# Two chained GroupNorm and relative-position attention layers as one hand-synchronised raw-engine kernel, with split float32r score matmuls and LoRA folded into the weights

A Trainium2 kernel in raw Bass, reviewed for correctness before it was run.

## The reference

~~~python
import numpy as np
import jax
import jax.numpy as jnp
def _softmax(x, axis=-1):
    return jax.nn.softmax(x, axis=axis)
def _gelu(x):
    return jax.nn.gelu(x, approximate=True)
def _silu(x):
    return jax.nn.silu(x)
def _sigmoid(x):
    return jax.nn.sigmoid(x)
def _layernorm(x, axis=-1, eps=1e-05):
    m = jnp.mean(x, axis=axis, keepdims=True)
    v = jnp.var(x, axis=axis, keepdims=True)
    return (x - m) / jnp.sqrt(v + eps)
def _scatter_add(tgt, idx, src, axis=0):
    return tgt.at[idx].add(src)
def _segment_sum(src, seg, n):
    return jax.ops.segment_sum(src, seg, n)
kernel_name = 'mk_conv_preact_d2_conv_nhwc768_r4_aff2fd'
def setup_inputs(seed: int=0):
    np.random.seed(seed)
    _w = jnp.asarray
    def _rec_inputs():
        import jax
        import jax.numpy as jnp
        _gk = jax.random.key(seed)
        x = -0.0005963 + 1.001 * jax.random.normal(jax.random.fold_in(_gk, 1), (1, 16, 16, 192), jnp.float32)
        return x
    x = _rec_inputs()
    def _L0_conv_setup():
        import jax, jax.numpy as jnp
        import numpy as np
        B, H, W = (1, 16, 16)
        NUM_HEADS, KEY_DIM = (12, 16)
        C = NUM_HEADS * KEY_DIM
        def get_rel_pos(q_size, k_size, rel_pos):
            coords = jnp.arange(q_size)[:, None] - jnp.arange(k_size)[None, :] + (k_size - 1)
            return rel_pos[coords]
        key = jax.random.key(seed)
        ks = jax.random.split(key, 11)
        s = 0.02
        return {'x': jax.random.normal(ks[0], (B, H, W, C), jnp.float32), 'wq': jax.random.normal(ks[1], (C, C), jnp.float32) * s, 'bq': jnp.zeros((C,), jnp.float32), 'wk': jax.random.normal(ks[2], (C, C), jnp.float32) * s, 'bk': jnp.zeros((C,), jnp.float32), 'wv': jax.random.normal(ks[3], (C, C), jnp.float32) * s, 'bv': jnp.zeros((C,), jnp.float32), 'wo': jax.random.normal(ks[4], (C, C), jnp.float32) * s, 'bo': jnp.zeros((C,), jnp.float32), 'rel_pos_h': jax.random.normal(ks[5], (2 * H - 1, KEY_DIM), jnp.float32) * s, 'rel_pos_w': jax.random.normal(ks[6], (2 * W - 1, KEY_DIM), jnp.float32) * s}
    _L0_conv_all = _L0_conv_setup()
    _L0_conv_in = {k: v for k, v in _L0_conv_all.items() if k in ('wq', 'bq', 'wk', 'bk', 'wv', 'bv', 'wo', 'bo', 'rel_pos_h', 'rel_pos_w')}
    del _L0_conv_all
    def _L1_conv_setup():
        import jax, jax.numpy as jnp
        import numpy as np
        DIM = 192
        NUM_HEADS = 12
        HEAD_DIM = DIM // NUM_HEADS
        H = W = 16
        RANK = 4
        LORA_SCALING = 1.0 / RANK
        def _get_rel_pos(size, rel_pos):
            coords = jnp.arange(size)[:, None] - jnp.arange(size)[None, :] + (size - 1)
            return rel_pos[coords]
        key = jax.random.key(seed)
        ks = jax.random.split(key, 11)
        s = 0.02
        return {'x': jax.random.normal(ks[0], (1, H, W, DIM), dtype=jnp.float32), 'W_qkv': jax.random.normal(ks[1], (3 * DIM, DIM), dtype=jnp.float32) * s, 'b_qkv': jax.random.normal(ks[2], (3 * DIM,), dtype=jnp.float32) * s, 'A_q': jax.random.normal(ks[3], (RANK, DIM), dtype=jnp.float32) * s, 'B_q': jax.random.normal(ks[4], (DIM, RANK), dtype=jnp.float32) * s, 'A_v': jax.random.normal(ks[5], (RANK, DIM), dtype=jnp.float32) * s, 'B_v': jax.random.normal(ks[6], (DIM, RANK), dtype=jnp.float32) * s, 'rel_h': jax.random.normal(ks[7], (2 * H - 1, HEAD_DIM), dtype=jnp.float32) * s, 'rel_w': jax.random.normal(ks[8], (2 * W - 1, HEAD_DIM), dtype=jnp.float32) * s, 'W_proj': jax.random.normal(ks[9], (DIM, DIM), dtype=jnp.float32) * s, 'b_proj': jax.random.normal(ks[10], (DIM,), dtype=jnp.float32) * s}
    _L1_conv_all = _L1_conv_setup()
    _L1_conv_in = {k: v for k, v in _L1_conv_all.items() if k in ('W_qkv', 'b_qkv', 'A_q', 'B_q', 'A_v', 'B_v', 'rel_h', 'rel_w', 'W_proj', 'b_proj')}
    del _L1_conv_all
    return {'x': x, 'L0_conv_wq': _L0_conv_in['wq'], 'L0_conv_bq': _L0_conv_in['bq'], 'L0_conv_wk': _L0_conv_in['wk'], 'L0_conv_bk': _L0_conv_in['bk'], 'L0_conv_wv': _L0_conv_in['wv'], 'L0_conv_bv': _L0_conv_in['bv'], 'L0_conv_wo': _L0_conv_in['wo'], 'L0_conv_bo': _L0_conv_in['bo'], 'L0_conv_rel_pos_h': _L0_conv_in['rel_pos_h'], 'L0_conv_rel_pos_w': _L0_conv_in['rel_pos_w'], 'L1_conv_W_qkv': _L1_conv_in['W_qkv'], 'L1_conv_b_qkv': _L1_conv_in['b_qkv'], 'L1_conv_A_q': _L1_conv_in['A_q'], 'L1_conv_B_q': _L1_conv_in['B_q'], 'L1_conv_A_v': _L1_conv_in['A_v'], 'L1_conv_B_v': _L1_conv_in['B_v'], 'L1_conv_rel_h': _L1_conv_in['rel_h'], 'L1_conv_rel_w': _L1_conv_in['rel_w'], 'L1_conv_W_proj': _L1_conv_in['W_proj'], 'L1_conv_b_proj': _L1_conv_in['b_proj']}
def reference(x, L0_conv_wq, L0_conv_bq, L0_conv_wk, L0_conv_bk, L0_conv_wv, L0_conv_bv, L0_conv_wo, L0_conv_bo, L0_conv_rel_pos_h, L0_conv_rel_pos_w, L1_conv_W_qkv, L1_conv_b_qkv, L1_conv_A_q, L1_conv_B_q, L1_conv_A_v, L1_conv_B_v, L1_conv_rel_h, L1_conv_rel_w, L1_conv_W_proj, L1_conv_b_proj):
    import jax
    import jax.numpy as jnp
    def _L0_conv_ref(x, wq, bq, wk, bk, wv, bv, wo, bo, rel_pos_h, rel_pos_w):
        import jax, jax.numpy as jnp
        import numpy as np
        B, H, W = (1, 16, 16)
        NUM_HEADS, KEY_DIM = (12, 16)
        C = NUM_HEADS * KEY_DIM
        def get_rel_pos(q_size, k_size, rel_pos):
            coords = jnp.arange(q_size)[:, None] - jnp.arange(k_size)[None, :] + (k_size - 1)
            return rel_pos[coords]
        Bn, Hh, Ww, Cc = x.shape
        nh, kd = (NUM_HEADS, KEY_DIM)
        scale = kd ** 0.5
        def proj_heads(w, b):
            y = x @ w + b
            y = y.reshape(Bn, Hh * Ww, nh, kd).transpose(0, 2, 1, 3)
            return y.reshape(Bn * nh, Hh * Ww, kd)
        q = proj_heads(wq, bq)
        k = proj_heads(wk, bk)
        v = proj_heads(wv, bv)
        attn = jnp.einsum('bqd,bkd->bqk', q * scale, k)
        Rh = get_rel_pos(Hh, Hh, rel_pos_h)
        Rw = get_rel_pos(Ww, Ww, rel_pos_w)
        rq = q.reshape(Bn * nh, Hh, Ww, kd)
        rel_h = jnp.einsum('bhwc,hkc->bhwk', rq, Rh)
        rel_w = jnp.einsum('bhwc,wkc->bhwk', rq, Rw)
        attn = attn.reshape(Bn * nh, Hh, Ww, Hh, Ww) + rel_h[..., :, None] + rel_w[..., None, :]
        attn = jax.nn.softmax(attn.reshape(Bn * nh, Hh * Ww, Hh * Ww), axis=-1)
        out = attn @ v
        out = out.reshape(Bn, nh, Hh, Ww, kd).transpose(0, 2, 3, 1, 4).reshape(Bn, Hh, Ww, Cc)
        return out @ wo + bo
    def _L1_conv_ref(x, W_qkv, b_qkv, A_q, B_q, A_v, B_v, rel_h, rel_w, W_proj, b_proj):
        import jax, jax.numpy as jnp
        import numpy as np
        DIM = 192
        NUM_HEADS = 12
        HEAD_DIM = DIM // NUM_HEADS
        H = W = 16
        RANK = 4
        LORA_SCALING = 1.0 / RANK
        def _get_rel_pos(size, rel_pos):
            coords = jnp.arange(size)[:, None] - jnp.arange(size)[None, :] + (size - 1)
            return rel_pos[coords]
        B, h, w, dim = x.shape
        nh, hd = (NUM_HEADS, HEAD_DIM)
        scale = hd ** (-0.5)
        n = h * w
        xf = x.reshape(B, n, dim)
        qkv = xf @ W_qkv.T + b_qkv
        dq = xf @ A_q.T @ B_q.T * LORA_SCALING
        dv = xf @ A_v.T @ B_v.T * LORA_SCALING
        qkv = qkv.at[..., :dim].add(dq).at[..., 2 * dim:].add(dv)
        qkv = qkv.reshape(B, n, 3, nh, hd).transpose(2, 0, 3, 1, 4).reshape(3, B * nh, n, hd)
        q, k, v = (qkv[0], qkv[1], qkv[2])
        attn = q * scale @ jnp.swapaxes(k, -2, -1)
        Rh = _get_rel_pos(h, rel_h)
        Rw = _get_rel_pos(w, rel_w)
        r_q = q.reshape(B * nh, h, w, hd)
        bias_h = jnp.einsum('bhwc,hkc->bhwk', r_q, Rh)
        bias_w = jnp.einsum('bhwc,wkc->bhwk', r_q, Rw)
        attn = (attn.reshape(B * nh, h, w, h, w) + bias_h[:, :, :, :, None] + bias_w[:, :, :, None, :]).reshape(B * nh, n, n)
        attn = jax.nn.softmax(attn, axis=-1)
        out = (attn @ v).reshape(B, nh, h, w, hd).transpose(0, 2, 3, 1, 4).reshape(B, h, w, dim)
        return out @ W_proj.T + b_proj
    def _gn(v, G=32, eps=1e-05):
        B_, H_, W_, C_ = v.shape
        g = v.reshape(B_, H_, W_, G, C_ // G)
        m = jnp.mean(g, axis=(1, 2, 4), keepdims=True)
        s = jnp.var(g, axis=(1, 2, 4), keepdims=True)
        return ((g - m) / jnp.sqrt(s + eps)).reshape(v.shape)
    def _ln_c(v, eps=1e-06):
        m = jnp.mean(v, axis=-1, keepdims=True)
        s = jnp.var(v, axis=-1, keepdims=True)
        return (v - m) / jnp.sqrt(s + eps)
    def _ln_t(v, eps=1e-05):
        m = jnp.mean(v, axis=-1, keepdims=True)
        s = jnp.var(v, axis=-1, keepdims=True)
        return (v - m) / jnp.sqrt(s + eps)
    def _to_tokens(v):
        B_, H_, W_, C_ = v.shape
        return v.reshape(B_, H_ * W_, C_)
    def _from_tokens(t, like):
        return t.reshape(like.shape)
    x = x + _L0_conv_ref(_gn(x), L0_conv_wq, L0_conv_bq, L0_conv_wk, L0_conv_bk, L0_conv_wv, L0_conv_bv, L0_conv_wo, L0_conv_bo, L0_conv_rel_pos_h, L0_conv_rel_pos_w)
    x = x + _L1_conv_ref(_gn(x), L1_conv_W_qkv, L1_conv_b_qkv, L1_conv_A_q, L1_conv_B_q, L1_conv_A_v, L1_conv_B_v, L1_conv_rel_h, L1_conv_rel_w, L1_conv_W_proj, L1_conv_b_proj)
    return x
_drawn_inputs = setup_inputs
def setup_inputs(seed=0):
    import zlib
    import numpy as np
    out = dict(_drawn_inputs(seed))
    spreads = {'L0_conv_bq': (0.0, 0.8),
     'L0_conv_bk': (0.0, 0.8),
     'L0_conv_bv': (0.0, 0.297),
     'L0_conv_bo': (0.0, 0.1)}
    factors = {'L0_conv_wq': 4.806,
     'L0_conv_wk': 4.626,
     'L0_conv_wv': 4.274,
     'L0_conv_rel_pos_h': 8.0,
     'L0_conv_rel_pos_w': 8.0,
     'L1_conv_W_qkv': 6.584,
     'L1_conv_b_qkv': 8.0,
     'L1_conv_A_q': 8.0,
     'L1_conv_B_q': 8.0,
     'L1_conv_A_v': 8.0,
     'L1_conv_B_v': 8.0,
     'L1_conv_rel_h': 8.0,
     'L1_conv_rel_w': 8.0,
     'L1_conv_W_proj': 5.146,
     'L1_conv_b_proj': 2.79}
    for name, (base, spread) in spreads.items():
        noise = np.random.default_rng([zlib.crc32(name.encode()), seed]).standard_normal(out[name].shape)
        drawn = base * np.exp(spread * noise) if base else spread * noise
        out[name] = jnp.asarray(drawn.astype(out[name].dtype))
    for name, factor in factors.items():
        out[name] = (out[name] * factor).astype(out[name].dtype)
    return out
~~~

## The kernel

A first version; none has passed the check yet.

The kernel runs both residual attention layers on chip, with explicit semaphores among the five engines and all eight PSUM banks assigned by hand. Queries, keys and relative-position terms are split into float32r high and low parts. Selection matmuls pack these into 128-row operands, so one matmul per tile gives scores with both position biases. Scores are computed once by query rows for the maximum and once transposed for the exponent; the negated maximum enters the transposed scores as an accumulating matmul. The second layer's weights are transposed on TensorE, and the LoRA products are accumulated onto them in PSUM.

~~~python
from contextlib import ExitStack
import concourse.bass as bass
from concourse import mybir
F32 = mybir.dt.float32
F32R = mybir.dt.float32r
ALU = mybir.AluOpType
ACT = mybir.ActivationFunctionType
AX = mybir.AxisListType
LAYERS = 2
P = 128
HW = 16
T = HW * HW
TT = T // P
C = 192
CH = 96
NC = C // CH
NH = 12
D = C // NH
G4 = 4
NG = NH // G4
PAIRS = NH // 2
GROUP = C // 32
R = 2 * HW - 1
RANK = 4
EPS = 1e-5
SCALE = [float(D) ** 0.5, float(D) ** -0.5]
LORA_SCALE = 1.0 / RANK
VW = 32
def attention_layers(nc, x, wq, bq, wk, bk, wv, bv, wo, bo, rel_h0, rel_w0,
                     w_qkv, b_qkv, a_q, b_q, a_v, b_v, rel_h1, rel_w1, w_proj, b_proj, out):
    ctx = ExitStack()
    with ctx:
        def sb(name, shape, dt=F32):
            return ctx.enter_context(nc.sbuf_tensor(name, shape, dt))
        def sem(name):
            return ctx.enter_context(nc.semaphore(name))
        ident = sb("ident", [P, P])
        anti = sb("anti", [R, R])
        gavg = sb("gavg", [CH, CH])
        gdev = sb("gdev", [CH, CH])
        pow_exp = sb("pow_exp", [CH, NC])
        onehot = sb("onehot", [P, HW, HW])
        head_mask = sb("head_mask", [P, G4])
        pick_q = sb("pick_q", [P, G4, P], F32R)
        pick_k = sb("pick_k", [P, G4, 64], F32R)
        pick_rh = sb("pick_rh", [P, G4, P], F32R)
        pick_rl = sb("pick_rl", [P, G4, P], F32R)
        ones4_raw = sb("ones4_raw", [4, 2, P])
        ones4 = sb("ones4", [4, 2, P], F32R)
        wqk = [sb(f"wqk{l}", [CH + 1, NC, 2 * C]) for l in range(LAYERS)]
        wvv = [sb(f"wvv{l}", [CH + 1, NC, C]) for l in range(LAYERS)]
        wout = [sb(f"wout{l}", [P, 2, C]) for l in range(LAYERS)]
        bo_col = sb("bo_col", [CH, NC])
        bproj = sb("bproj", [P, C])
        wraw = sb("wraw", [CH, 6, C])
        wpraw = sb("wpraw", [CH, NC, C])
        lora_a = sb("lora_a", [RANK, 2, C])
        lora_b = sb("lora_b", [CH, 2, NC, RANK])
        lora_bt = sb("lora_bt", [RANK, 2, C])
        rel_raw = sb("rel_raw", [R, 4, D])
        rel_rep = sb("rel_rep", [R, 4, 8, D])
        rel_hi = sb("rel_hi", [P, LAYERS, 2 * R], F32R)
        rel_lo = sb("rel_lo", [P, LAYERS, 2 * R], F32R)
        table = [sb(f"table{l}", [P, 2, 2, R, G4], F32R) for l in range(LAYERS)]
        xin = sb("xin", [P, TT, C])
        xt = [sb(f"xt{l}", [CH, NC, T]) for l in range(LAYERS)]
        stats = sb("stats", [CH, LAYERS, NC, 6])
        mv = sb("mv", [CH, LAYERS, NC, 2])
        gmd = sb("gmd", [CH, LAYERS, 4])
        ev = sb("ev", [CH, LAYERS, NC])
        vare = sb("vare", [CH, LAYERS, NC])
        rstd = sb("rstd", [CH, LAYERS, NC])
        xn = sb("xn", [CH + 1, NC, T])
        zq = sb("zq", [P, NG, T], F32R)
        zk = sb("zk", [P, NG, T], F32R)
        va = sb("va", [P, TT, NH, VW])
        rr_hi = sb("rr_hi", [P, NG, T], F32R)
        rr_lo = sb("rr_lo", [P, NG, T], F32R)
        qs = sb("qs", [P, NH, T], F32R)
        ks = sb("ks", [P, NH, T], F32R)
        nm = sb("nm", [P, PAIRS, 4])
        nmhl = sb("nmhl", [P, PAIRS, TT, 2, 2], F32R)
        nmt = sb("nmt", [4, PAIRS, T], F32R)
        pt = sb("pt", [P, PAIRS, 2, TT, T])
        ot = sb("ot", [P, NG, T])
        rinv = sb("rinv", [P, NG, TT, G4])
        on = sb("on", [P, TT, C])
        ont = sb("ont", [P, 2, T])
        xres = sb("xres", [P, TT, C])
        res = sb("res", [P, TT, C])
        ps = ctx.enter_context(nc.psum_tensor("ps", [P, 8, 512], F32))
        ld_x, ld_wqk, ld_wv, ld_rel, ld_wo, ld_bo = (sem(n) for n in (
            "ld_x", "ld_wqk", "ld_wv", "ld_rel", "ld_wo", "ld_bo"))
        ld_qkv, ld_b1, ld_lora, ld_proj, ld_bproj, stored = (sem(n) for n in (
            "ld_qkv", "ld_b1", "ld_lora", "ld_proj", "ld_bproj", "stored"))
        zeroed, made_ident, made_anti, made_gavg, made_ones4, made_xones, made_va = (sem(n) for n in (
            "zeroed", "made_ident", "made_anti", "made_gavg", "made_ones4", "made_xones", "made_va"))
        made_gdev, made_mask, made_pick, made_rep = (sem(n) for n in (
            "made_gdev", "made_mask", "made_pick", "made_rep"))
        pick_zero, made_keys = sem("pick_zero"), sem("made_keys")
        (xt_ps, tab_ps, gn_ps, qk_ps, v_ps, rel_ps, ksel_ps, qsel_ps, s_ps, st_ps, nmt_ps, o_ps,
         oq_ps, ont_ps, y_ps, bt_ps, wt_ps, wpt_ps, xr_ps) = (sem(n) for n in (
            "xt_ps", "tab_ps", "gn_ps", "qk_ps", "v_ps", "rel_ps", "ksel_ps", "qsel_ps", "s_ps",
            "st_ps", "nmt_ps", "o_ps", "oq_ps", "ont_ps", "y_ps", "bt_ps", "wt_ps", "wpt_ps", "xr_ps"))
        (xt_sb, relhi_sb, z_hi, rr_hi_sb, ks_act, qs_act, nmt_sb, p_sb, ot_sb, ont_sb, bt_sb,
         wt_sb, wpt_sb) = (sem(n) for n in (
            "xt_sb", "relhi_sb", "z_hi", "rr_hi_sb", "ks_act", "qs_act", "nmt_sb", "p_sb", "ot_sb",
            "ont_sb", "bt_sb", "wt_sb", "wpt_sb"))
        (rello_sb, tab_sb, bn, gn, xn_sb, z_lo, v_sb, rr_lo_sb, ks_dve, qs_dve, max_sb, nm_hi,
         nm_lo, ri_sb, on_sb, x1_sb, xr_sb, res_sb) = (sem(n) for n in (
            "rello_sb", "tab_sb", "bn", "gn", "xn_sb", "z_lo", "v_sb", "rr_lo_sb", "ks_dve",
            "qs_dve", "max_sb", "nm_hi", "nm_lo", "ri_sb", "on_sb", "x1_sb", "xr_sb", "res_sb"))
        rstd_sb = sem("rstd_sb")
        GN_BANK = [4, 1]
        V_BANK = 3
        REL_BANK = 4
        K_BANK = [0, 1, 2, 3, 0, 1]
        Q_BANK = [2, 3, 4, 5, 6, 7]
        S_BANK = [0, 2]
        ST_BANK, O_BANK, NM_BANK = 4, 6, 7
        ONT_BANK = [7, 0]
        Y_BANK = 2
        ON_ROWS = [P, C - P]
        tokens = x.rearrange("b h w c -> (b h w) c").rearrange("(t p) c -> p t c", p=P)
        out_tokens = out.rearrange("b h w c -> (b h w) c").rearrange("(t p) c -> p t c", p=P)
        def row(v):
            return v.rearrange("(a n) -> a n", a=1)
        def chunks(w):
            return w.rearrange("(k p) n -> p k n", p=CH)
        block = ctx.enter_context(nc.Block())
        @block.sync
        def _(sp):
            sp.dma_start(xin[:, :, :], tokens).then_inc(ld_x, 16)
            sp.dma_start(wqk[0][0:CH, :, 0:C], chunks(wq)).then_inc(ld_wqk, 16)
            sp.dma_start(wqk[0][0:CH, :, C:2 * C], chunks(wk)).then_inc(ld_wqk, 16)
            sp.dma_start(wvv[0][0:CH, :, :], chunks(wv)).then_inc(ld_wv, 16)
            sp.dma_start(wqk[0][CH:CH + 1, 0, 0:C], row(bq)).then_inc(ld_wqk, 16)
            sp.dma_start(wqk[0][CH:CH + 1, 0, C:2 * C], row(bk)).then_inc(ld_wqk, 16)
            sp.dma_start(wvv[0][CH:CH + 1, 0, :], row(bv)).then_inc(ld_wv, 16)
            sp.dma_start(wraw[:, :, :], chunks(w_qkv)).then_inc(ld_qkv, 16)
            sp.dma_start(wpraw[:, :, :], chunks(w_proj)).then_inc(ld_proj, 16)
            sp.dma_start(wqk[1][CH:CH + 1, 0, :], row(b_qkv)[:, 0:2 * C]).then_inc(ld_b1, 16)
            sp.dma_start(wvv[1][CH:CH + 1, 0, :], row(b_qkv)[:, 2 * C:3 * C]).then_inc(ld_b1, 16)
            sp.dma_start(bproj[:, :], row(b_proj).to_broadcast([P, C])).then_inc(ld_bproj, 16)
            for s, (a, b) in enumerate(((a_q, b_q), (a_v, b_v))):
                sp.dma_start(lora_a[:, s, :], a).then_inc(ld_lora, 16)
                sp.dma_start(lora_b[:, s, :, :], chunks(b)).then_inc(ld_lora, 16)
            for t in range(TT):
                sp.wait_ge(res_sb, t + 1)
                sp.dma_start(out_tokens[:, t, :], res[:, t, :]).then_inc(stored, 16)
            sp.wait_ge(stored, 16 * TT)
        def rel_src(which, half):
            v = ps[0:64, REL_BANK + 2 * which + half, 0:8 * NG * HW]
            if which == 0:
                return v.rearrange("p (h g w) -> p g h w", g=NG, w=HW)
            return v.rearrange("p (w g h) -> p g h w", g=NG, h=HW)
        def rel_dst(tile, which, half):
            v = tile[64 * which:64 * which + 64, :, :].rearrange("p g (h w) -> p g h w", w=HW)
            return v[:, :, 8 * half:8 * half + 8, :] if which == 0 else v[:, :, :, 8 * half:8 * half + 8]
        def chunk_rows(which, g):
            m = 64 * (g + NG * which)
            return ps[m % P:m % P + 64, m // P, 0:T]
        @block.gpsimd
        def _(pool):
            pool.memset(ident[:, :], 0.0).then_inc(zeroed, 1)
            pool.wait_ge(zeroed, 1)
            pool.affine_select(out=ident[:, :], in_=ident[:, :], compare_op=ALU.not_equal, fill=1.0,
                               base=0, pattern=[[-1, P]], channel_multiplier=1).then_inc(made_ident, 1)
            pool.memset(gavg[:, :], 1.0 / GROUP).then_inc(zeroed, 1)
            pool.memset(anti[:, :], 0.0).then_inc(zeroed, 1)
            pool.wait_ge(zeroed, 3)
            pool.affine_select(out=anti[:, :], in_=anti[:, :], compare_op=ALU.not_equal, fill=1.0,
                               base=-(R - 1), pattern=[[1, R]], channel_multiplier=1).then_inc(made_anti, 1)
            gv = gavg[:, :].rearrange("p (g k) -> p g k", k=GROUP)
            pool.affine_select(out=gv, in_=gv, compare_op=ALU.is_ge, fill=0.0, base=0,
                               pattern=[[-GROUP, CH // GROUP], [0, GROUP]],
                               channel_multiplier=1).then_inc(zeroed, 1)
            pool.wait_ge(zeroed, 4)
            pool.affine_select(out=gv, in_=gv, compare_op=ALU.is_ge, fill=0.0, base=GROUP - 1,
                               pattern=[[GROUP, CH // GROUP], [0, GROUP]],
                               channel_multiplier=-1).then_inc(made_gavg, 1)
            pool.memset(pow_exp[:, :], -0.5).then_inc(zeroed, 1)
            pool.memset(onehot[:, :, :], 0.0).then_inc(zeroed, 1)
            for n, steps in enumerate(([-1, 0], [0, -1], [-1, 0], [0, -1])):
                pool.wait_ge(zeroed, 6 + n)
                pool.affine_select(out=onehot[:, :, :], in_=onehot[:, :, :], compare_op=ALU.not_equal,
                                   fill=1.0, base=-(64 + D * n), pattern=[[s_, HW] for s_ in steps],
                                   channel_multiplier=1).then_inc(zeroed, 1)
            pool.wait_ge(gn, 4)
            pool.tensor_tensor(rstd[:, 0, :], vare[:, 0, :], pow_exp[:, :], ALU.pow).then_inc(rstd_sb, 1)
            pool.memset(va[:, :, :, D:VW], 0.0).then_inc(zeroed, 1)
            pool.memset(ones4_raw[:, :, :], 1.0).then_inc(zeroed, 1)
            pool.wait_ge(zeroed, 12)
            pool.memset(va[:, :, :, D:D + 1], 1.0).then_inc(made_va, 1)
            pool.affine_select(out=ones4_raw[:, :, :], in_=ones4_raw[:, :, :],
                               compare_op=ALU.is_ge, fill=0.0, base=0, pattern=[[-2, 2], [0, P]],
                               channel_multiplier=1).then_inc(zeroed, 1)
            pool.wait_ge(zeroed, 13)
            pool.affine_select(out=ones4[:, :, :], in_=ones4_raw[:, :, :],
                               compare_op=ALU.is_ge, fill=0.0, base=1, pattern=[[2, 2], [0, P]],
                               channel_multiplier=-1).then_inc(made_ones4, 1)
            pool.wait_ge(gn, 8)
            pool.tensor_tensor(rstd[:, 1, :], vare[:, 1, :], pow_exp[:, :], ALU.pow).then_inc(rstd_sb, 1)
        @block.scalar
        def _(act):
            for n, rel in enumerate((rel_h0, rel_w0, rel_h1, rel_w1)):
                act.dma_start(rel_raw[:, n, :], rel).then_inc(ld_rel, 16)
            def copy(dst, src, scale=1.0):
                return act.activation(dst, src, ACT.Copy, scale=scale)
            act.wait_ge(xt_ps, 2)
            copy(xt[0][:, 1, :], ps[0:CH, 1, 0:T]).then_inc(xt_sb, 1)
            act.wait_ge(bn, 1)
            copy(xt[0][:, 0, :], ps[0:CH, 0, 0:T]).then_inc(xt_sb, 1)
            act.dma_start(wout[0][:, 0, :], wo[0:P, :]).then_inc(ld_wo, 16)
            act.dma_start(wout[0][0:C - P, 1, :], wo[P:C, :]).then_inc(ld_wo, 16)
            act.wait_ge(ld_rel, 64)
            for n in range(4):
                copy(rel_rep[:, n, :, :],
                     rel_raw[:, n, :].unsqueeze(1).to_broadcast([R, 8, D])).then_inc(made_rep, 1)
            act.wait_ge(made_ident, 1)
            by_head = ident[:, :].rearrange("p (s j c) -> p j s c", s=2, j=G4)
            by_pos = ident[:, :].rearrange("p (k j) -> p j k", j=G4)
            for n in range(2):
                copy(pick_k[:, :, :].rearrange("p j (s r c) -> p r j s c", s=2, r=2)[:, n],
                     by_head).then_inc(made_pick, 1)
            act.wait_ge(tab_ps, 1)
            for l in range(LAYERS):
                copy(rel_hi[:, l, :], ps[:, 2, l * 2 * R:(l + 1) * 2 * R],
                     scale=1.0 / SCALE[l]).then_inc(relhi_sb, 1)
            for n in range(2):
                copy(pick_q[:, :, 0:64].rearrange("p j (r s c) -> p r j s c", s=2, r=2)[:, n],
                     by_head).then_inc(made_pick, 1)
            copy(pick_rh[:, :, 64:96], by_pos).then_inc(made_pick, 1)
            copy(pick_rl[:, :, 96:128], by_pos).then_inc(made_pick, 1)
            act.wait_ge(zeroed, 10)
            copy(ks[64:P, :, :], onehot[64:P, :, :].rearrange("p a b -> p (a b)").unsqueeze(1)
                 .to_broadcast([64, NH, T])).then_inc(made_keys, 1)
            def key_tiles(l, p):
                act.wait_ge(ksel_ps, PAIRS * l + p + 1)
                copy(ks[0:64, 2 * p:2 * p + 2, :].rearrange("p a t -> p (a t)"),
                     ps[0:64, K_BANK[p], :]).then_inc(ks_act, 1)
            def out_columns(l, g):
                act.wait_ge(o_ps, NG * l + g + 1)
                copy(ot[:, g, :], ps[:, O_BANK, 0:T]).then_inc(ot_sb, 1)
            for l in range(LAYERS):
                if l == 1:
                    act.wait_ge(bt_ps, 1)
                    copy(lora_bt[:, :, :].rearrange("p a n -> p (a n)"), ps[0:RANK, 4, 0:2 * C],
                         scale=LORA_SCALE).then_inc(bt_sb, 1)
                    for ic in range(NC):
                        act.wait_ge(wt_ps, ic + 1)
                        copy(wqk[1][0:CH, ic, :], ps[0:CH, 5 + ic, 0:2 * C]).then_inc(wt_sb, 1)
                    act.wait_ge(wt_ps, 3)
                    copy(wvv[1][0:CH, :, :].rearrange("p k n -> p (k n)"),
                         ps[0:CH, 7, 0:2 * C]).then_inc(wt_sb, 1)
                    act.wait_ge(wpt_ps, 1)
                    copy(wout[1][:, 0, :], ps[:, 4, 0:C]).then_inc(wpt_sb, 1)
                    copy(wout[1][0:C - P, 1, :], ps[0:C - P, 4, C:2 * C]).then_inc(wpt_sb, 1)
                for which in range(2):
                    for g in range(NG):
                        act.wait_ge(qk_ps, 3 * l + (64 * (g + NG * which)) // P + 1)
                        copy((zq, zk)[which][0:64, g, :], chunk_rows(which, g)).then_inc(z_hi, 1)
                if l == 0:
                    act.dma_start(bo_col[:, :], bo.rearrange("(k p) -> p k", p=CH),
                                  allow_slow_non_contiguous=True).then_inc(ld_bo, 16)
                for which in range(2):
                    for half in range(2):
                        act.wait_ge(rel_ps, 4 * l + 2 * which + half + 1)
                        copy(rel_dst(rr_hi, which, half), rel_src(which, half)).then_inc(rr_hi_sb, 1)
                    if which == 0:
                        key_tiles(l, 0)
                        key_tiles(l, 2)
                    else:
                        key_tiles(l, 4)
                for p in (0, 2, 4):
                    act.wait_ge(qsel_ps, PAIRS * l + p + 1)
                    copy(qs[:, 2 * p:2 * p + 2, :].rearrange("p a t -> p (a t)"),
                         ps[:, Q_BANK[p], :]).then_inc(qs_act, 1)
                for p in range(PAIRS):
                    act.wait_ge(nmt_ps, PAIRS * l + p + 1)
                    copy(nmt[:, p, :], ps[0:4, NM_BANK, 0:T]).then_inc(nmt_sb, 1)
                    if p % 2 == 1 and p >= 3:
                        out_columns(l, (p - 3) // 2)
                    act.wait_ge(st_ps, PAIRS * l + p + 1)
                    act.activation(pt[:, p, :, :, :].rearrange("p a k t -> p a (k t)"),
                                   ps[:, ST_BANK:ST_BANK + 2, :], ACT.Exp,
                                   scale=SCALE[l]).then_inc(p_sb, 1)
                out_columns(l, NG - 1)
                for kc in range(2):
                    act.wait_ge(ont_ps, 2 * l + kc + 1)
                    copy(ont[0:ON_ROWS[kc], kc, :],
                         ps[0:ON_ROWS[kc], ONT_BANK[kc], 0:T]).then_inc(ont_sb, 1)
        @block.vector
        def _(dve):
            dve.memset(xn[CH:CH + 1, 0, :], 1.0).then_inc(made_xones, 1)
            dve.memset(pick_q[:, :, 64:P].bitcast(F32), 0.0).then_inc(pick_zero, 1)
            dve.memset(pick_rh[:, :, 0:64].bitcast(F32), 0.0).then_inc(pick_zero, 1)
            dve.memset(pick_rh[:, :, 96:P].bitcast(F32), 0.0).then_inc(pick_zero, 1)
            dve.memset(pick_rl[:, :, 0:96].bitcast(F32), 0.0).then_inc(pick_zero, 1)
            dve.wait_ge(made_ident, 1)
            dve.tensor_reduce(head_mask[:, :], ident[:, :].rearrange("p (s j c) -> p j s c", s=2, j=G4),
                              AX.XY, ALU.add).then_inc(made_mask, 1)
            dve.wait_ge(made_gavg, 1)
            dve.tensor_tensor(gdev[:, :], ident[0:CH, 0:CH], gavg[:, :], ALU.subtract).then_inc(made_gdev, 1)
            def key_tiles(l, p):
                dve.wait_ge(ksel_ps, PAIRS * l + p + 1)
                dve.tensor_copy(ks[0:64, 2 * p:2 * p + 2, :].rearrange("p a t -> p (a t)"),
                                ps[0:64, K_BANK[p], :]).then_inc(ks_dve, 1)
            def normalise(l, g):
                dve.wait_ge(oq_ps, NG * l + g + 1)
                q = ps[:, O_BANK, T:2 * T].rearrange("p (t j d) -> p t j d", t=TT, j=G4)
                dve.reciprocal(rinv[:, g, :, :], q[:, :, :, D]).then_inc(ri_sb, 1)
                dve.wait_ge(ri_sb, NG * l + g + 1)
                dve.tensor_tensor(
                    on[:, :, 64 * g:64 * g + 64].rearrange("p t (j d) -> p t j d", d=D), q[:, :, :, 0:D],
                    rinv[:, g, :, :].unsqueeze(3).to_broadcast([P, TT, G4, D]), ALU.mult).then_inc(on_sb, 1)
            for l in range(LAYERS):
                if l == 0:
                    dve.wait_ge(xt_ps, 1)
                    dve.bn_stats(stats[:, 0, 0, :], ps[0:CH, 0, 0:T]).then_inc(bn, 1)
                    dve.wait_ge(xt_sb, 1)
                    dve.bn_stats(stats[:, 0, 1, :], xt[0][:, 1, :]).then_inc(bn, 1)
                else:
                    for ic in range(NC):
                        dve.wait_ge(y_ps, ic + 1)
                        if ic == 0:
                            dve.wait_ge(ld_bo, 16)
                            dve.wait_ge(xt_sb, 2)
                        dve.scalar_tensor_tensor(out=xt[1][:, ic, :], in0=ps[0:CH, Y_BANK + ic, 0:T],
                                                 scalar=bo_col[:, ic:ic + 1], in1=xt[0][:, ic, :],
                                                 op0=ALU.add, op1=ALU.add).then_inc(x1_sb, 1)
                    for ic in range(NC):
                        dve.wait_ge(x1_sb, ic + 1)
                        dve.bn_stats(stats[:, 1, ic, :], xt[1][:, ic, :]).then_inc(bn, 1)
                for ic in range(NC):
                    dve.wait_ge(bn, 4 * l + ic + 1)
                    dve.bn_aggr(mv[:, l, ic, :], stats[:, l, ic, :]).then_inc(bn, 1)
                dve.wait_ge(gn_ps, 2 * l + 1)
                dve.tensor_copy(gmd[:, l, :], ps[0:CH, GN_BANK[l], 0:4]).then_inc(gn, 1)
                dve.wait_ge(gn, 4 * l + 1)
                for ic in range(NC):
                    dve.scalar_tensor_tensor(out=ev[:, l, ic:ic + 1], in0=gmd[:, l, 2 + ic:3 + ic],
                                             scalar=gmd[:, l, 2 + ic:3 + ic], in1=mv[:, l, ic, 1:2],
                                             op0=ALU.mult, op1=ALU.add).then_inc(gn, 1)
                dve.wait_ge(gn_ps, 2 * l + 2)
                dve.tensor_scalar(vare[:, l, :], ps[0:CH, GN_BANK[l], 4:6], EPS, None,
                                  ALU.add).then_inc(gn, 1)
                if l == 0:
                    dve.wait_ge(relhi_sb, LAYERS)
                    for k in range(LAYERS):
                        dve.scalar_tensor_tensor(out=rel_lo[:, k, :], in0=ps[:, 2, k * 2 * R:(k + 1) * 2 * R],
                                                 scalar=1.0 / SCALE[k], in1=rel_hi[:, k, :].bitcast(F32),
                                                 op0=ALU.mult, op1=ALU.subtract).then_inc(rello_sb, 1)
                dve.wait_ge(rstd_sb, l + 1)
                for ic in range(NC):
                    dve.tensor_scalar(xn[0:CH, ic, :], xt[l][:, ic, :], gmd[:, l, ic:ic + 1],
                                      rstd[:, l, ic:ic + 1], ALU.subtract, ALU.mult).then_inc(xn_sb, 1)
                if l == 0:
                    dve.wait_ge(made_mask, 1)
                    for k in range(LAYERS):
                        dve.wait_ge(rello_sb, k + 1)
                        for part, half in enumerate((rel_hi, rel_lo)):
                            dve.tensor_tensor(
                                table[k][:, part, :, :, :].rearrange("p s r j -> p (s r) j"),
                                half[:, k, :].bitcast(F32).unsqueeze(2).to_broadcast([P, 2 * R, G4]),
                                head_mask[:, :].unsqueeze(1).to_broadcast([P, 2 * R, G4]),
                                ALU.mult).then_inc(tab_sb, 1)
                for which in range(2):
                    for g in range(NG):
                        z = (zq, zk)[which]
                        dve.wait_ge(z_hi, 6 * l + NG * which + g + 1)
                        dve.tensor_tensor(z[64:P, g, :], chunk_rows(which, g), z[0:64, g, :].bitcast(F32),
                                          ALU.subtract).then_inc(z_lo, 1)
                dve.wait_ge(v_ps, l + 1)
                dve.tensor_copy(va[:, :, :, 0:D], ps[:, V_BANK, 0:TT * C].rearrange(
                    "p (t h d) -> p t h d", t=TT, d=D)).then_inc(v_sb, 1)
                if l == 1:
                    dve.wait_ge(ld_bproj, 16)
                    dve.wait_ge(xr_ps, 1)
                    dve.tensor_tensor(xres[:, :, :], ps[:, 6, 0:TT * C].rearrange("p (t n) -> p t n", t=TT),
                                      bproj[:, :].unsqueeze(1).to_broadcast([P, TT, C]),
                                      ALU.add).then_inc(xr_sb, 1)
                for which in range(2):
                    for half in range(2):
                        n = 4 * l + 2 * which + half + 1
                        dve.wait_ge(rr_hi_sb, n)
                        dve.tensor_tensor(rel_dst(rr_lo, which, half), rel_src(which, half),
                                          rel_dst(rr_hi, which, half).bitcast(F32),
                                          ALU.subtract).then_inc(rr_lo_sb, 1)
                    if which == 0:
                        key_tiles(l, 1)
                        key_tiles(l, 3)
                    else:
                        key_tiles(l, 5)
                for p in (1, 3, 5):
                    dve.wait_ge(qsel_ps, PAIRS * l + p + 1)
                    dve.tensor_copy(qs[:, 2 * p:2 * p + 2, :].rearrange("p a t -> p (a t)"),
                                    ps[:, Q_BANK[p], :]).then_inc(qs_dve, 1)
                for p in range(PAIRS):
                    n = PAIRS * l + p + 1
                    b = S_BANK[p % 2]
                    dve.wait_ge(s_ps, n)
                    dve.tensor_reduce(nm[:, p, :], ps[:, b:b + 2, :].rearrange("p a (t k) -> p (a t) k", k=T),
                                      AX.X, ALU.max, negate=True).then_inc(max_sb, 1)
                    by_tile = nm[:, p, :].rearrange("p (a t) -> p t a", t=TT)
                    dve.wait_ge(max_sb, n)
                    dve.tensor_copy(nmhl[:, p, :, :, 0], by_tile).then_inc(nm_hi, 1)
                    dve.wait_ge(nm_hi, n)
                    dve.tensor_tensor(nmhl[:, p, :, :, 1], by_tile, nmhl[:, p, :, :, 0].bitcast(F32),
                                      ALU.subtract).then_inc(nm_lo, 1)
                for g in range(NG):
                    normalise(l, g)
                if l == 1:
                    for t in range(TT):
                        dve.wait_ge(y_ps, NC + t + 1)
                        dve.tensor_tensor(res[:, t, :], ps[:, Y_BANK + t, 0:C], xres[:, t, :],
                                          ALU.add).then_inc(res_sb, 1)
        @block.tensor
        def _(pe):
            mm = pe.matmul
            pe.wait_ge(ld_x, 16)
            pe.wait_ge(made_ident, 1)
            for ic in range(NC):
                for t in range(TT):
                    last = pe.transpose(ps[0:CH, ic, t * P:(t + 1) * P], xin[:, t, ic * CH:(ic + 1) * CH],
                                        ident[:, :])
                last.then_inc(xt_ps, 1)
            pe.wait_ge(made_anti, 1)
            pe.wait_ge(made_rep, 4)
            for n in range(4):
                last = mm(ps[:, 2, n * R:(n + 1) * R], rel_rep[:, n, :, :].rearrange("r b c -> r (b c)"),
                          anti[:, :], start=True, stop=True)
            last.then_inc(tab_ps, 1)
            def group_means(l):
                pe.wait_ge(bn, 4 * l + 4)
                pe.wait_ge(made_gavg, 1)
                pe.wait_ge(made_gdev, 1)
                mm(ps[0:CH, GN_BANK[l], 0:2], gavg[:, :], mv[:, l, :, 0], start=True, stop=True)
                mm(ps[0:CH, GN_BANK[l], 2:4], gdev[:, :], mv[:, l, :, 0], start=True,
                   stop=True).then_inc(gn_ps, 1)
            def group_variance(l):
                pe.wait_ge(gn, 4 * l + 3)
                mm(ps[0:CH, GN_BANK[l], 4:6], gavg[:, :], ev[:, l, :], start=True,
                   stop=True).then_inc(gn_ps, 1)
            def turn(dst, src, first, last):
                return mm(dst, src, ident[0:CH, 0:CH], start=first, stop=last, is_transpose=True,
                          skip_group_check=True)
            def scores(l, p):
                if p == 0:
                    pe.wait_ge(made_keys, 1)
                    pe.wait_ge(ks_act, 3 * l + 3)
                    pe.wait_ge(ks_dve, 3 * l + 3)
                if p % 2 == 0:
                    pe.wait_ge(qs_act, 3 * l + p // 2 + 1)
                else:
                    pe.wait_ge(qs_dve, 3 * l + p // 2 + 1)
                if p >= 2:
                    pe.wait_ge(max_sb, PAIRS * l + p - 1)
                for a in range(2):
                    for t in range(TT):
                        last = mm(ps[:, S_BANK[p % 2] + a, t * T:(t + 1) * T],
                                  qs[:, 2 * p + a, t * P:(t + 1) * P], ks[:, 2 * p + a, :],
                                  start=True, stop=True)
                last.then_inc(s_ps, 1)
            def scores_t(l, p):
                if p == 0:
                    pe.wait_ge(qs_act, 3 * l + 2)
                    pe.wait_ge(qs_dve, 3 * l + 2)
                else:
                    pe.wait_ge(p_sb, PAIRS * l + p)
                for a in range(2):
                    for t in range(TT):
                        mm(ps[:, ST_BANK + a, t * T:(t + 1) * T], ks[:, 2 * p + a, t * P:(t + 1) * P],
                           qs[:, 2 * p + a, :], start=(t == 0), stop=False, skip_group_check=True)
            def turn_max(l, p):
                if p == 0:
                    pe.wait_ge(qs_dve, 3 * l + 3)
                pe.wait_ge(nm_lo, PAIRS * l + p + 1)
                for t in range(TT):
                    last = pe.transpose(ps[0:4, NM_BANK, t * P:(t + 1) * P],
                                        nmhl[:, p, t, :, :].bitcast(F32).rearrange("p a s -> p (a s)"),
                                        ident[:, :])
                last.then_inc(nmt_ps, 1)
            def add_max(l, p):
                if l == 0 and p == 0:
                    pe.wait_ge(made_ones4, 1)
                pe.wait_ge(nmt_sb, PAIRS * l + p + 1)
                for a in range(2):
                    for t in range(TT):
                        last = mm(ps[:, ST_BANK + a, t * T:(t + 1) * T], ones4[:, a, :], nmt[:, p, :],
                                  start=False, stop=True, skip_group_check=True)
                last.then_inc(st_ps, 1)
            def probs_v(l, g):
                if g == 0:
                    pe.wait_ge(qs_act, 3 * l + 3)
                    pe.wait_ge(v_sb, l + 1)
                    pe.wait_ge(made_va, 1)
                else:
                    pe.wait_ge(on_sb, NG * l + g)
                pe.wait_ge(p_sb, PAIRS * l + 2 * g + 2)
                for t in range(TT):
                    for j in range(G4):
                        last = mm(ps[32 * j:32 * j + 32, O_BANK, 0:T], va[:, t, G4 * g + j, :],
                                  pt[:, 2 * g + j // 2, j % 2, t, :], start=(t == 0), stop=(t == TT - 1))
                last.then_inc(o_ps, 1)
            def turn_out(l, g):
                pe.wait_ge(ot_sb, NG * l + g + 1)
                for t in range(TT):
                    last = pe.transpose(ps[:, O_BANK, T + t * P:T + (t + 1) * P],
                                        ot[:, g, t * P:(t + 1) * P], ident[:, :])
                last.then_inc(oq_ps, 1)
            def turn_on(l, kc):
                pe.wait_ge(on_sb, NG * l + 2 + kc)
                for t in range(TT):
                    last = pe.transpose(ps[0:ON_ROWS[kc], ONT_BANK[kc], t * P:(t + 1) * P],
                                        on[:, t, kc * P:kc * P + ON_ROWS[kc]], ident[:, :])
                last.then_inc(ont_ps, 1)
            for l in range(LAYERS):
                group_means(l)
                if l == 1:
                    pe.wait_ge(bt_sb, 1)
                    for ic in range(NC):
                        mm(ps[0:CH, 5 + ic, 0:C], lora_a[:, 0, ic * CH:(ic + 1) * CH], lora_bt[:, 0, :],
                           start=False, stop=True, skip_group_check=True).then_inc(wt_ps, 1)
                    for ic in range(NC):
                        last = mm(ps[0:CH, 7, ic * C:(ic + 1) * C], lora_a[:, 1, ic * CH:(ic + 1) * CH],
                                  lora_bt[:, 1, :], start=False, stop=True, skip_group_check=True)
                    last.then_inc(wt_ps, 1)
                group_variance(l)
                if l == 1:
                    pe.wait_ge(ld_proj, 16)
                    for b in range(NC):
                        pe.transpose(ps[:, 4, b * CH:(b + 1) * CH], wpraw[:, b, 0:P], ident[0:CH, 0:CH])
                        last = pe.transpose(ps[0:C - P, 4, C + b * CH:C + (b + 1) * CH], wpraw[:, b, P:C],
                                            ident[0:CH, 0:CH])
                    last.then_inc(wpt_ps, 1)
                pe.wait_ge(xn_sb, 2 * l + 2)
                if l == 0:
                    pe.wait_ge(made_xones, 1)
                    pe.wait_ge(ld_wqk, 64)
                else:
                    pe.wait_ge(ld_b1, 32)
                    pe.wait_ge(wt_sb, 2)
                for m in range(3):
                    mm(ps[:, m, 0:T], wqk[l][:, 0, m * P:(m + 1) * P], xn[:, 0, :], start=True, stop=False)
                    mm(ps[:, m, 0:T], wqk[l][0:CH, 1, m * P:(m + 1) * P], xn[0:CH, 1, :], start=False,
                       stop=True).then_inc(qk_ps, 1)
                if l == 0:
                    pe.wait_ge(ld_wv, 32)
                else:
                    pe.wait_ge(wt_sb, 3)
                for t in range(TT):
                    mm(ps[:, V_BANK, t * C:(t + 1) * C], xn[:, 0, t * P:(t + 1) * P], wvv[l][:, 0, :],
                       start=True, stop=False)
                    last = mm(ps[:, V_BANK, t * C:(t + 1) * C], xn[0:CH, 1, t * P:(t + 1) * P],
                              wvv[l][0:CH, 1, :], start=False, stop=True)
                last.then_inc(v_ps, 1)
                if l == 1:
                    for t in range(TT):
                        for ic in range(NC):
                            last = pe.transpose(ps[:, 6, t * C + ic * CH:t * C + (ic + 1) * CH],
                                                xt[1][:, ic, t * P:(t + 1) * P], ident[0:CH, 0:CH])
                    last.then_inc(xr_ps, 1)
                if l == 0:
                    pe.wait_ge(tab_sb, 4)
                else:
                    pe.wait_ge(wpt_sb, 2)
                pe.wait_ge(z_lo, 6 * l + NG)
                for which in range(2):
                    if which == 1 and l == 1:
                        pe.wait_ge(xr_sb, 1)
                    for i in range(HW):
                        if which == 0:
                            moving = zq[:, :, i * HW:(i + 1) * HW]
                        else:
                            moving = zq[:, :, :].rearrange("p g (h w) -> p g h w", w=HW)[:, :, :, i]
                        b, c = REL_BANK + 2 * which + i // 8, (i % 8) * NG * HW
                        for part in range(2):
                            last = mm(ps[0:64, b, c:c + NG * HW],
                                      table[l][:, part, which, HW - 1 - i:2 * HW - 1 - i, :].rearrange(
                                          "p r j -> p (r j)"), moving, start=(part == 0), stop=(part == 1))
                        if i % 8 == 7:
                            last.then_inc(rel_ps, 1)
                    for p in ((0, 1, 2, 3), (4, 5))[which]:
                        if p == 0:
                            pe.wait_ge(made_pick, 2)
                            pe.wait_ge(z_lo, 6 * l + 6)
                            pe.wait_ge(v_sb, l + 1)
                        if p == 4:
                            pe.wait_ge(ks_act, 3 * l + 1)
                        if p == 5:
                            pe.wait_ge(ks_dve, 3 * l + 1)
                        for a in range(2):
                            h = 2 * p + a
                            last = mm(ps[0:64, K_BANK[p], a * T:(a + 1) * T], pick_k[:, h % G4, :],
                                      zk[:, h // G4, :], start=True, stop=True)
                        last.then_inc(ksel_ps, 1)
                pe.wait_ge(pick_zero, 4)
                pe.wait_ge(made_pick, 6)
                pe.wait_ge(rr_lo_sb, 4 * l + 4)
                for p in range(PAIRS):
                    if p == 0:
                        pe.wait_ge(ks_act, 3 * l + 2)
                    if p == 1:
                        pe.wait_ge(ks_dve, 3 * l + 2)
                    for a in range(2):
                        h = 2 * p + a
                        dst = ps[:, Q_BANK[p], a * T:(a + 1) * T]
                        mm(dst, pick_q[:, h % G4, :], zq[:, h // G4, :], start=True, stop=False)
                        mm(dst, pick_rh[:, h % G4, :], rr_hi[:, h // G4, :], start=False, stop=False)
                        last = mm(dst, pick_rl[:, h % G4, :], rr_lo[:, h // G4, :], start=False, stop=True)
                    last.then_inc(qsel_ps, 1)
                scores(l, 0)
                scores(l, 1)
                scores_t(l, 0)
                for p in range(PAIRS):
                    turn_max(l, p)
                    if p + 2 < PAIRS:
                        scores(l, p + 2)
                    add_max(l, p)
                    if p % 2 == 0 and p >= 2:
                        probs_v(l, p // 2 - 1)
                    if p % 2 == 1 and p >= 3:
                        turn_out(l, (p - 3) // 2)
                    if p + 1 < PAIRS:
                        scores_t(l, p + 1)
                probs_v(l, NG - 1)
                turn_on(l, 0)
                turn_out(l, NG - 1)
                turn_on(l, 1)
                if l == 0:
                    pe.wait_ge(ld_wo, 32)
                for m in range(2):
                    for kc in range(2):
                        pe.wait_ge(ont_sb, 2 * l + kc + 1)
                        k = ON_ROWS[kc]
                        if l == 0:
                            last = mm(ps[0:CH, Y_BANK + m, 0:T], wout[0][0:k, kc, m * CH:(m + 1) * CH],
                                      ont[0:k, kc, :], start=(kc == 0), stop=(kc == 1))
                        else:
                            last = mm(ps[:, Y_BANK + m, 0:C], ont[0:k, kc, m * P:(m + 1) * P],
                                      wout[1][0:k, kc, :], start=(kc == 0), stop=(kc == 1))
                    last.then_inc(y_ps, 1)
                if l == 0:
                    pe.wait_ge(ld_lora, 64)
                    for s in range(2):
                        for k in range(NC):
                            last = pe.transpose(ps[0:RANK, 4, s * C + k * CH:s * C + (k + 1) * CH],
                                                lora_b[:, s, k, :], ident[0:CH, 0:CH])
                    last.then_inc(bt_ps, 1)
                    pe.wait_ge(ld_qkv, 16)
                    for ic in range(NC):
                        for b in range(4):
                            turn(ps[0:CH, 5 + ic, b * CH:(b + 1) * CH], wraw[:, b, ic * CH:(ic + 1) * CH],
                                 b == 0, b == 3)
                    for ic in range(NC):
                        for b in range(2):
                            turn(ps[0:CH, 7, ic * C + b * CH:ic * C + (b + 1) * CH],
                                 wraw[:, 4 + b, ic * CH:(ic + 1) * CH], ic + b == 0, ic + b == 2)
_INS = ["x", "L0_conv_wq", "L0_conv_bq", "L0_conv_wk", "L0_conv_bk", "L0_conv_wv", "L0_conv_bv", "L0_conv_wo",
        "L0_conv_bo", "L0_conv_rel_pos_h", "L0_conv_rel_pos_w", "L1_conv_W_qkv", "L1_conv_b_qkv", "L1_conv_A_q",
        "L1_conv_B_q", "L1_conv_A_v", "L1_conv_B_v", "L1_conv_rel_h", "L1_conv_rel_w", "L1_conv_W_proj",
        "L1_conv_b_proj"]
def kernel(**inputs):
    import numpy as _np
    import concourse.bacc as _bacc
    from concourse import mybir as _mybir
    from concourse.bass_utils import run_bass_kernel_spmd as _run
    nc = _bacc.Bacc("TRN2", target_bir_lowering=False, num_devices=1)
    arrays, args = {}, []
    for name in _INS:
        a = _np.ascontiguousarray(inputs[name])
        arrays[f"in_{name}_dram"] = a
        args.append(nc.dram_tensor(f"in_{name}_dram", a.shape, _mybir.dt.from_np(a.dtype), kind="ExternalInput").ap())
    args.append(nc.dram_tensor("out_0_dram", (1, HW, HW, C), F32, kind="ExternalOutput").ap())
    attention_layers(nc, *args)
    r = _run(nc, [arrays], core_ids=[0])
    return r.results[0]["out_0_dram"]
~~~

## The check

The check is the build for the chip, then a run in the instruction-level simulator with its race detector on. The run must end, and the outputs must be finite and agree with the reference within bounds. The ways it can end:

A. it passes
B. a data race: two accesses to the same memory (SBUF, PSUM or DRAM) that nothing orders, a PSUM bank conflict among them
C. a semaphore race: a wait that different increments can meet, or an increment or clear that is not ordered with a wait and can change what the wait sees
D. deadlock or hang: instructions wait on each other for ever, whether the build finds the cycle, the simulator stops, or the run times out
E. NaN or inf turns up in an output or on the way
F. wrong values: finite, but they differ from the reference by more than the check allows
G. a read of memory that was never written or still holds another tile's data, or an access out of bounds
H. the build refuses the kernel: no space, an operand or instruction that the hardware rules do not allow, or a check of the builder such as low-precision accumulation
I. the chip stops the program with an error

## The review, before the run

**Capacity.** SBUF comes to roughly 130 KiB per partition. `ps` is exactly the 16 KiB of PSUM. About 76 semaphores are used.

**Counts.**
- `zeroed` reaches 10 after the four one-hot selects, 12 after the `va` and `ones4_raw` memsets, and 13 after the first `ones4_raw` select. Every wait matches.
- `bn` and `gn` advance by 4 per layer, `z_hi` and `z_lo` by 6, `rel_ps` by 4, `ks_*` and `qs_*` by 3.
- DMA semaphores shared by several loads are awaited only at full totals: `ld_wqk` 64, `ld_rel` 64, `ld_lora` 64, `ld_wv` 32, `ld_b1` 32, `ld_wo` 32.

**Banks.**
- 0/1: ACT copies x chunk 0 only after `act.wait_ge(bn, 1)`, so it never meets DVE's `bn_stats` in bank 0.
- K selections 4 and 5 reuse banks 0 and 1 behind `ks_act` and `ks_dve` at 3l+1. Scores reuse them behind 3l+3.
- Q selections take banks 2 to 7 after `rr_lo_sb` 4l+4 and the two key-copy waits.
- Score banks alternate behind `max_sb`. Transposed scores wait for `p_sb`.
- Bank 6: `probs_v` waits for `on_sb`, and `turn_out` waits for `ot_sb`.
- Bank 7 passes from Q to maxima to `ont` through `qs_dve`, `nmt_sb` and program order.
- The weight transposes left in banks 5 to 7 are untouched until the LoRA matmuls. `GN_BANK[1]` is 1.

**Shared bank.** ACT's `z_hi` copy of group 1 can overlap DVE's `z_lo` read of group 0. Both are in bank 0, on partitions 64–127 and 0–63. The Trainium skill's PSUM page says different quadrants of one bank may be accessed together. A detector that tracked whole banks would object.

**Deadlock.** The tightest spot is `probs_v(1)` at p=4, which needs `normalise(0)`. DVE reaches that only after all six maxima. `scores(5)` is issued at p=3 and `turn_out(0)` also at p=3, so the chain closes. Pool's wait on `gn` 4 comes after the `zeroed` 10 that ACT needs.

**Same-engine hazards.** Statistics, maxima, reciprocals and Pool selects have their own waits. `mv` and `xres` are ordered through PE.

**Accumulation.** `scores_t` starts a bank once (`start=(t == 0)`). The second half finds clear bits and overwrites, then `add_max` adds. `turn` follows the same rule. The LoRA matmul needs an fp32 transpose to set written bits; the PSUM page says it does.

**Layout.**
- The reversed table slice begins at 15−i, which gives index i−k+15.
- `pick_k` yields hi, hi, lo, lo and `pick_q` yields hi, lo, hi, lo, so all four products occur.
- Row 4k+j of `rr` lands on row 64+k, matching the one-hot keys.
- The denominator is row 32j+16.
- Group variance is the mean of channel variance plus squared deviation.
- LoRA columns are Q (0:C of banks 5 and 6) and V (bank 7). Residuals and both output biases are present.

**Uninitialised reads.** Row 96 of `xn` and of the weights is read only at k=0, where it is written. The unused columns of `va`, `pick_q`, `pick_rh` and `pick_rl` are zeroed.

**Numerics.** The split operands keep sharp logits accurate. The subtracted maximum cancels in the ratio, and each sum is near 1 or above.

**Least trusted.** Operand legality deserves the least trust, because these notes do not settle it.
- Zeros enter float32r tiles through `.bitcast(F32)` memsets.
- `affine_select` writes float32r, and Pool runs `ALU.pow`.
- One float32r moving operand has an innermost stride of 16 elements.
- `probs_v` opens four interleaved groups at partitions 0, 32, 64 and 96 with no explicit tile position. The tensor engine page allows those starts, and different quadrants have separate written bits.

No line contradicts the stated rules, so the remaining risk is mostly a build refusal or a detector stricter than the chip.

A 0.51, B 0.11, C 0.03, D 0.03, E 0.02, F 0.08, G 0.03, H 0.17, I 0.02

Forecast: A

## The result

The version passed the check.

## Why

One run decides the outcome: this version passed. No run with a part left out is shown, so the reasons below come from the code, and every slip described is not run.

**Order of the attention loop.** TensorE reaches `probs_v(l, 1)` in trip p=4, and its first wait there is `pe.wait_ge(on_sb, NG * l + g)`, which asks for `normalise(l, 0)`. On VectorE that call stands after the loop over all six maxima. TensorE issues `scores(l, 5)` in trip p=3 (`if p + 2 < PAIRS`) and `turn_out(l, 0)` later in that trip, so the sixth maximum and `oq_ps` can both arrive. ScalarE matches: `out_columns(l, 0)` comes in its own p=3 trip, before the `st_ps` wait. With `turn_out(l, 0)` after `probs_v(l, 1)`, TensorE would wait on VectorE and VectorE on `oq_ps` for ever.

**Accumulation into half-filled banks.** In `scores_t` only the first half of each bank carries a start, `start=(t == 0)`. The second half finds its written bits clear and overwrites. `add_max` then adds with `start=False`. A start on both halves would clear the first half's bits, and `add_max` would replace those scores with the negated maximum.

`turn` needs the same care, because the LoRA product is added later in layer 1. Only `b == 0`, or `ic + b == 0` in bank 7, starts. A start on every transpose would let the LoRA matmul overwrite earlier weight columns. Banks 5 to 7 are left alone between the two steps.

**Reuse of the transposed-score banks.** For p of 1 and more, `scores_t` rewrites banks 4 and 5 after `pe.wait_ge(p_sb, PAIRS * l + p)`, so the exponent has finished reading the previous pair's scores. For p=0 the waits `qs_act` 3l+2 and `qs_dve` 3l+2 cover the earlier Q tiles in those banks. Without the `p_sb` wait, TensorE could write while ScalarE read.

**Two engines in one bank.** ScalarE's `z_hi` copy for group 1 and VectorE's `z_lo` for group 0 both read bank 0, and nothing orders them. They use partitions 64–127 and 0–63. The check did not object. The run does not show whether they actually overlapped in time.

**An indirect order.** In layer 0, VectorE reads `xt[0][:, 0, :]` to form `xn`, yet its only direct wait on those copies is `dve.wait_ge(xt_sb, 1)`, which covers chunk 1. Chunk 0 is covered by ScalarE's program order: the copy comes before the `rel_rep` and `rel_hi` copies. VectorE then waits `dve.wait_ge(relhi_sb, LAYERS)`, and `gn_ps` also follows `pe.wait_ge(made_rep, 4)`. Moving the relative-position setup ahead of the chunk copy would remove both links and leave a race.

**Numbers.** `pick_k` lays out hi, hi, lo, lo and `pick_q` hi, lo, hi, lo, so all four partial products occur. The bias is divided by `SCALE[l]` in `rel_hi` and `rel_lo` and restored by `scale=SCALE[l]` in the exponent. Dropping the 1/scale would give a bias four times too large in layer 0 and four times too small in layer 1.

The evidence does not settle the error margin, or whether the low parts are needed to stay inside the bounds.

## On a chip

No run on a chip is shown. The Trainium skill's page "PSUM — Partial Sum Buffer" reports that two engines in different quadrants of one bank ran clean on trn2, and that an fp32 transpose sets the written bits, which supports the `z_hi`/`z_lo` overlap and the LoRA accumulation. Nothing shown compares the chip's float32r rounding or GpSimd's `ALU.pow` with the simulator's, so the margin there is open.

## The review in hindsight

The forecast was right. One step that supports it followed the trips of the attention loop: "`scores(5)` is issued at p=3 and `turn_out(0)` also at p=3, so the chain closes." That answered what the review called the tightest spot for a deadlock with code order. The bank list did the same for PSUM reuse.

The shared-bank doubt was sound: it named the two accesses, gave their partitions, and marked a whole-bank detector as a remaining risk. The pass shows that this check did not object in this run. The doubts over operand legality were also answered, since the build accepted the operands.

One real gap remains. Among the ordering checks the review wrote that "`mv` and `xres` are ordered through PE", but it did not mention `xt[0]` chunk 0, which VectorE reads in layer 0 with no direct wait for `xt_sb` 2. The order holds only through later ScalarE work. Listing each producer of the `xn` operands against VectorE's earlier waits would have shown this, and it was a more fragile place than several that were listed.

## What to carry to other kernels

In a hand-synchronised kernel, write out each engine's trips side by side around every wait whose producer stands after a whole loop on another engine. Where several matmuls fill disjoint columns of one PSUM bank, on the same 32-partition quadrants, and all of those columns are still to be accumulated onto after the last of these matmuls, check that only the first one issued there carries a start, since a start clears the written bits of the whole bank on the quadrants it touches. Matmuls into other quadrants of the bank are not covered by that start; in `probs_v` each quadrant has a start of its own. For each read without a direct wait, find the chain that orders it and note which unrelated instructions it depends on.
